# A change to a kernel

A Trainium2 kernel in Tile. Each change is traced through the code before it is run; then its result is given, and at the end why.

## The inputs

From the reference program:

~~~python
kernel_name = 'mk_adj_resnorm_d2_adj_512_c99611'
def setup_inputs(seed: int = 0):
    np.random.seed(seed)
    _w = jnp.asarray
    def _rec_inputs():
        import jax
        import jax.numpy as jnp
        _gk = jax.random.key(seed)
        x = -0.0002928 + 1 * jax.random.normal(jax.random.fold_in(_gk, 1), (128, 128, 512), jnp.float32)
        _a = jax.random.bernoulli(jax.random.fold_in(_gk, 2), 0.125, (128, 128, 128))
        adj = _a
        return x, adj
    x, adj = _rec_inputs()
    def _L0_gnn_setup():
        import jax, jax.numpy as jnp
        import numpy as np
        QUERY_DIM = 512
        HEADS = 4
        DIM_HEAD = 64
        INNER = HEADS * DIM_HEAD
        B, N = (4, 2048)
        key = jax.random.key(seed)
        ks = jax.random.split(key, 6)
        s = 1.0 / np.sqrt(QUERY_DIM)
        x = jax.random.normal(ks[0], (B, N, QUERY_DIM), dtype=jnp.float32)
        adjacency_mask = jax.random.randint(ks[1], (B, N, N), 0, 2) > 0
        Wq = jax.random.normal(ks[2], (QUERY_DIM, INNER), dtype=jnp.float32) * s
        Wk = jax.random.normal(ks[3], (QUERY_DIM, INNER), dtype=jnp.float32) * s
        Wv = jax.random.normal(ks[4], (QUERY_DIM, INNER), dtype=jnp.float32) * s
        Wo = jax.random.normal(ks[5], (INNER, QUERY_DIM), dtype=jnp.float32) * (1.0 / np.sqrt(INNER))
        bo = jnp.zeros((QUERY_DIM,), dtype=jnp.float32)
        return {'x': x, 'adjacency_mask': adjacency_mask, 'Wq': Wq, 'Wk': Wk, 'Wv': Wv, 'Wo': Wo, 'bo': bo}
    _L0_gnn_all = _L0_gnn_setup()
    _L0_gnn_in = {k: v for k, v in _L0_gnn_all.items() if k in ('Wq', 'Wk', 'Wv', 'Wo', 'bo', )}
    del _L0_gnn_all
    def _L1_gnn_setup():
        import jax, jax.numpy as jnp
        import numpy as np
        EMB = 512
        HEADS = 8
        HEAD_DIM = 64
        INNER = HEADS * HEAD_DIM
        B, S = (2, 2048)
        SCALE = HEAD_DIM ** (-0.5)
        MIN_SCORE = -1000000000.0
        LN_EPS = 1e-05
        key = jax.random.key(seed)
        ks = jax.random.split(key, 6)
        x = jax.random.normal(ks[0], (B, S, EMB), dtype=jnp.float32)
        graph_mask = jax.random.uniform(ks[1], (B, S, S)) < 0.05
        gamma = jnp.ones((EMB,), jnp.float32)
        beta = jnp.zeros((EMB,), jnp.float32)
        w_qkv = jax.random.normal(ks[2], (3 * INNER, EMB), jnp.float32) * EMB ** (-0.5)
        w_out = jax.random.normal(ks[3], (EMB, INNER), jnp.float32) * INNER ** (-0.5)
        b_out = jnp.zeros((EMB,), jnp.float32)
        return {'x': x, 'graph_mask': graph_mask, 'gamma': gamma, 'beta': beta, 'w_qkv': w_qkv, 'w_out': w_out, 'b_out': b_out}
    _L1_gnn_all = _L1_gnn_setup()
    _L1_gnn_in = {k: v for k, v in _L1_gnn_all.items() if k in ('gamma', 'beta', 'w_qkv', 'w_out', 'b_out', )}
    del _L1_gnn_all
    return {
        "x": x,
        "adj": adj,
        "L0_gnn_Wq": _L0_gnn_in["Wq"],
        "L0_gnn_Wk": _L0_gnn_in["Wk"],
        "L0_gnn_Wv": _L0_gnn_in["Wv"],
        "L0_gnn_Wo": _L0_gnn_in["Wo"],
        "L0_gnn_bo": _L0_gnn_in["bo"],
        "L1_gnn_gamma": _L1_gnn_in["gamma"],
        "L1_gnn_beta": _L1_gnn_in["beta"],
        "L1_gnn_w_qkv": _L1_gnn_in["w_qkv"],
        "L1_gnn_w_out": _L1_gnn_in["w_out"],
        "L1_gnn_b_out": _L1_gnn_in["b_out"],
    }
~~~

## The kernel

This version passes the check below.

~~~python
from contextlib import ExitStack
import numpy as np
import concourse.bass as bass
import concourse.tile as tile
from concourse import mybir
from concourse._compat import with_exitstack
from concourse.masks import make_identity
F32 = mybir.dt.float32
U8 = mybir.dt.uint8
AF = mybir.ActivationFunctionType
ALU = mybir.AluOpType
AX = mybir.AxisListType
PSUM = bass.MemoryType.PSUM
P = 128
D = 64
G = 2
EPS = 1e-5
NEG0 = -float(np.finfo(np.float32).max)
NEG1 = -1e9
SCALE = D ** -0.5
@with_exitstack
def kernel_body(ctx: ExitStack, tc: tile.TileContext, x, adj, wq, wk, wv, wo, bo,
                            gamma, beta, w_qkv, w_out, b_out, out):
    nc = tc.nc
    B, N, E = x.shape
    KC = E // P
    NG = B // G
    T = G * N
    INNER = (wq.shape[1], w_out.shape[1])
    HEADS = (INNER[0] // D, INNER[1] // D)
    const = ctx.enter_context(tc.tile_pool(name="const", bufs=1))
    one = ctx.enter_context(tc.tile_pool(name="one", bufs=1))
    two = ctx.enter_context(tc.tile_pool(name="two", bufs=2))
    three = ctx.enter_context(tc.tile_pool(name="three", bufs=3))
    six = ctx.enter_context(tc.tile_pool(name="six", bufs=6))
    dram = ctx.enter_context(tc.tile_pool(name="dram", bufs=2, space=bass.MemoryType.DRAM))
    ps_mm = ctx.enter_context(tc.tile_pool(name="ps_mm", bufs=4, space=PSUM))
    ps_st = ctx.enter_context(tc.tile_pool(name="ps_st", bufs=1, space=PSUM))
    ctx.enter_context(tc.manual_schedule())
    def mm_tile(name):
        return ps_mm.tile([P, 512], F32, tag="mm", name=name)
    later, latest = [], []
    def flush(what=later):
        while what:
            what.pop(0)()
    R, M = {}, {}
    spare = []
    def spare_rows(pool, tag, n):
        rows_n = pool.tile([P, n, E], F32, tag=tag, name=f"raw_{tag}_{len(spare)}")
        spare.extend(rows_n[:, i] for i in range(n))
    for i in range(4):
        spare_rows(six, "r", 2)
    for tag, n in (("qk1", 4), ("v1", 2), ("xT1", 2)):
        spare_rows(one, tag, n)
    def load(g):
        if g >= NG:
            return
        R[g] = six.tile([P, G, E], F32, tag="r", name=f"r_{g}")
        M[g] = six.tile([P, G, N], U8, tag="m", name=f"m_{g}")
        nc.sync.dma_start(R[g], x[g * G:(g + 1) * G].rearrange("b n e -> n b e"))
        nc.sync.dma_start(M[g], adj[g * G:(g + 1) * G].rearrange("b i j -> i b j"))
    load(0)
    ident = const.tile([P, P], F32, name="ident")
    make_identity(nc, ident)
    eye = const.tile([P, P], U8, name="eye")
    nc.vector.tensor_copy(eye, ident)
    mhalf = const.tile([P, 4], F32, name="mhalf")
    nc.gpsimd.memset(mhalf, -0.5)
    HF = INNER[0] // 2
    w0 = const.tile([P, KC, 2, 3, HF], F32, name="w0")
    ws0 = const.tile([P, 3, KC // 2, 3, HF], F32, name="ws0")
    for h in range(2):
        for i, w in enumerate((wq, wk, wv)):
            nc.sync.dma_start(w0[:, :, h, i, :], w[:, h * HF:(h + 1) * HF].rearrange("(c p) f -> p c f", p=P))
    load(1)
    wo0 = const.tile([P, INNER[0] // P, E], F32, name="wo0")
    nc.sync.dma_start(wo0, wo.rearrange("(c p) f -> p c f", p=P))
    bias0 = const.tile([P, E], F32, name="bias0")
    nc.sync.dma_start(bias0, bo[None, :].to_broadcast([P, E]))
    bias1 = const.tile([P, E], F32, name="bias1")
    nc.sync.dma_start(bias1, b_out[None, :].to_broadcast([P, E]))
    w1 = const.tile([P, KC, 3 * INNER[1]], F32, name="w1")
    wo1 = const.tile([P, INNER[1] // P, E], F32, name="wo1")
    gb_raw = const.tile([2 * KC, P], F32, name="gb_raw")
    gb = const.tile([P, 2 * KC], F32, name="gb")
    setup = []
    def load_transposed(dst, src, name, scaled=0):
        rows, cols = src.shape
        raws = []
        for r in range(rows // P):
            raw = spare.pop(0)
            nc.sync.dma_start(raw, src[r * P:(r + 1) * P, :])
            raws.append(raw)
        def part(r):
            raw = raws[r]
            pt = mm_tile(f"{name}t_{r}")
            for c in range(cols // P):
                nc.tensor.transpose(pt[:, c * P:(c + 1) * P], raw[:, c * P:(c + 1) * P], ident)
            to = dst[:, :, r * P:(r + 1) * P]
            pt = pt.rearrange("p (c f) -> p c f", f=P)
            if r * P < scaled:
                nc.scalar.activation(to, pt, AF.Copy, scale=SCALE)
            elif r % 2:
                nc.scalar.copy(to, pt)
            else:
                nc.vector.tensor_copy(to, pt)
        setup.extend(lambda r=r: part(r) for r in range(rows // P))
    nc.sync.dma_start(gb_raw[:KC], gamma.rearrange("(c p) -> c p", p=P))
    nc.sync.dma_start(gb_raw[KC:], beta.rearrange("(c p) -> c p", p=P))
    def turn_gamma_beta():
        pt = mm_tile("gb_t")
        nc.tensor.transpose(pt[:, :2 * KC], gb_raw, ident[:2 * KC, :2 * KC])
        nc.vector.tensor_copy(gb, pt[:, :2 * KC])
    I1 = INNER[1]
    KH = KC // 2
    w1qk = w1[:, :, :2 * I1].rearrange("p c (t h f) -> p c t h f", t=2, h=2)
    w1v = w1[:, :, 2 * I1:].rearrange("p c (h f) -> p c h f", h=2)
    wsqk = const.tile([P, 3, KH, 2, I1 // 2], F32, name="wsqk")
    wsv = const.tile([P, 3, KH, I1 // 2], F32, name="wsv")
    def weight_sums(w, ws):
        for c in range(KH):
            if w is w1qk:
                b11, b12 = w[:, c, :, 0], w[:, c, :, 1]
                b21, b22 = w[:, KH + c, :, 0], w[:, KH + c, :, 1]
            else:
                b11, b12 = w[:, c, 0], w[:, c, 1]
                b21, b22 = w[:, KH + c, 0], w[:, KH + c, 1]
            combine(b11, b12, b21, b22, ws[:, 0, c], ws[:, 1, c], ws[:, 2, c])
    def combine(b11, b12, b21, b22, t2, t3, t4):
        nc.vector.tensor_sub(t3, b22, b12)
        nc.vector.tensor_sub(b12, b12, b11)
        nc.vector.tensor_sub(t2, b22, b12)
        nc.vector.tensor_sub(t4, b21, t2)
    def weight_sums_0():
        combine(*(w0[:, c:c + KH, h].rearrange("p c t f -> p c (t f)") for c in (0, KH) for h in range(2)),
                *(ws0[:, i].rearrange("p c t f -> p c (t f)") for i in range(3)))
    WSO = tuple(const.tile([P, 3, i // P // 2, E // 2], F32, name=f"wso{l}") for l, i in enumerate(INNER))
    def weight_sums_out(l):
        hk = INNER[l] // P // 2
        w = (wo0, wo1)[l]
        combine(*(w[:, c:c + hk, h * E // 2:(h + 1) * E // 2] for c in (0, hk) for h in range(2)),
                *(WSO[l][:, i] for i in range(3)))
    load_transposed(w1, w_qkv, "w_qkv", scaled=INNER[1])
    setup.append(turn_gamma_beta)
    load_transposed(wo1, w_out, "w_out")
    WO = (wo0, wo1)
    RATIO, XT, QK, V, QKV = {}, {}, {}, {}, {}
    def put(t, name):
        scr = dram.tile(list(t.shape), F32, tag=name.split("_")[0], name=name)
        nc.sync.dma_start(scr, t)
        return scr
    def fetch(dst, scr):
        src = scr.rearrange("(a r) q x -> r q a x", r=32)
        for q in range(4):
            nc.sync.dma_start(dst[32 * q:32 * q + 32], src[:, q])
    SCR, RAW = {}, {}
    def turn(l, g):
        if not 0 <= g < NG:
            return
        t = one.tile([P, 4, G * KC * 32], F32, tag="turned_in", name=f"turned{l}_{g}")
        for b in range(G):
            nc.vector.transpose(t.rearrange("p a (b c i) -> p a b c i", b=G, c=KC)[:, :, b],
                                R[g][:, b].rearrange("p (c a i) -> p a c i", a=4, i=32))
        SCR[l] = put(t, f"scr{l}_{g}")
    def arrive(l, g):
        if not 0 <= g < NG:
            return
        RAW[l] = one.tile([P, 4, G, KC, 32], F32, tag="raw", name=f"raw{l}_{g}")
        fetch(RAW[l].rearrange("p a b c i -> p a (b c i)"), SCR[l])
    def transposed(g):
        xT = XT[0, g] = one.tile([P, KC, T], F32, tag="xT0", name=f"xT0_{g}")
        for b in range(G):
            pt = mm_tile(f"xt{g}_{b}")
            for c in range(KC):
                nc.tensor.transpose(pt[:, c * N:(c + 1) * N], R[g][:, b, c * P:(c + 1) * P], ident)
            (nc.scalar.copy, nc.vector.tensor_copy)[b](xT[:, :, b * N:(b + 1) * N],
                                                       pt.rearrange("p (c n) -> p c n", c=KC))
        sums(0, g)
    def in_order(g):
        if not 0 <= g < NG:
            return
        xT = XT[0, g] = one.tile([P, KC, T], F32, tag="xT0", name=f"xT0_{g}")
        for b in range(G):
            nc.scalar.copy(xT[:, :, b * N:(b + 1) * N].rearrange("p c (a j) -> p a c j", a=4),
                           RAW[0][:, :, b])
        sums(0, g)
    def finish(g, half):
        if not 0 <= g < NG:
            return
        raw = RAW[1]
        if half == 0:
            XT[1, g] = one.tile([P, KC, T], F32, tag="xT1", name=f"xT1_{g}")
        xT = XT[1, g]
        for c in range(half * KH, (half + 1) * KH):
            nc.scalar.activation(xT[:, c, :].rearrange("p (b a j) -> p b a j", b=G, a=4),
                                 raw[:, :, :, c, :].rearrange("p a b j -> p b a j"),
                                 AF.Identity, bias=gb[:, KC + c:KC + c + 1], scale=gb[:, c:c + 1])
        if half == 1:
            sums(1, g)
    def sums(l, g):
        xs = XS[l, g] = one.tile([P, 4, KH, N], F32, tag=f"xs{l}", name=f"xs{l}_{g}")
        halves_sums(xs, XT[l, g].rearrange("p (h c) (b n) -> p b h c n", h=2, b=2))
    def halves_sums(xs, a):
        s1, s2, s3, s4 = (xs[:, i] for i in range(4))
        for o, a0, a1, op in ((s1, a[:, 1, 0], a[:, 1, 1], ALU.add),
                              (s2, s1, a[:, 0, 0], ALU.subtract),
                              (s4, a[:, 0, 1], s2, ALU.subtract),
                              (s3, a[:, 0, 0], a[:, 1, 0], ALU.subtract)):
            nc.gpsimd.tensor_tensor(o, a0, a1, op=op)
    XS, ACC, EV = {}, {}, {}
    INTO = {1: ("a", True), 2: ("c", True), 6: ("a", False), 5: ("f", True), 7: ("a", False),
            4: ("a", False), 3: ("f", False)}
    def product(kind, g, i):
        if not 0 <= g < NG:
            return
        xT = XT[1, g].rearrange("p (h c) (b n) -> p b h c n", h=2, b=2)
        xs = XS[1, g]
        left = {1: xT[:, 0, 0], 2: xT[:, 0, 1], 3: xs[:, 3], 4: xT[:, 1, 1], 5: xs[:, 0],
                6: xs[:, 1], 7: xs[:, 2]}[i]
        w, ws = (w1qk, wsqk) if kind == "qk" else (w1v, wsv)
        def right(c):
            return {1: lambda: w[:, c, :, 0] if kind == "qk" else w[:, c, 0],
                    2: lambda: w[:, KH + c, :, 0] if kind == "qk" else w[:, KH + c, 0],
                    3: lambda: w[:, KH + c, :, 1] if kind == "qk" else w[:, KH + c, 1],
                    4: lambda: ws[:, 2, c], 5: lambda: w[:, c, :, 1] if kind == "qk" else w[:, c, 1],
                    6: lambda: ws[:, 0, c], 7: lambda: ws[:, 1, c]}[i]()
        which, first = INTO[i]
        if first and which == "c":
            ACC[kind, which] = mm_tile(f"{kind}{which}_{g}")
        elif first:
            ACC[kind, which] = ps_st.tile([P, 512], F32, tag=which, name=f"{kind}{which}_{g}")
        acc = ACC[kind, which]
        if kind == "qk":
            todo = [(acc[:, (t * 2 + j) * P:(t * 2 + j + 1) * P], right(c)[:, t, j * P:(j + 1) * P],
                     left[:, c], c) for t in range(2) for j in range(2) for c in range(KH)]
        else:
            todo = [(acc[:, :I1 // 2], left[:, c], right(c), c) for c in range(KH)]
        for n, (o, lhsT, rhs, c) in enumerate(todo):
            nc.tensor.matmul(o, lhsT, rhs, start=first and n == 0, stop=n == len(todo) - 1,
                             skip_group_check=True)
        taken(kind, g, i, acc)
    def taken(kind, g, i, acc):
        if i == 1:
            if kind == "qk":
                QK[1, g] = one.tile([P, 2 * I1 // P, T], F32, tag="qk1", name=f"qk1_{g}")
            else:
                V[1, g] = one.tile([P, G, I1], F32, tag="v1", name=f"v1_{g}")
        n = 512 if kind == "qk" else I1 // 2
        src = acc[:, :n]
        def whole(b, h):
            if kind == "qk":
                return QK[1, g].rearrange("p (t h j) n -> p t h j n", t=2, h=2)[:, :, h, :, b * N:(b + 1) * N]
            return V[1, g][:, b, h * n:(h + 1) * n]
        def like(ap, b, h):
            return ap.rearrange("p (t j n) -> p t j n", t=2, j=2) if kind == "qk" else ap
        if i in (1, 5, 6):
            e = one.tile([P, 512], F32, tag=f"e{i}", name=f"e{kind}{i}_{g}")[:, :n]
            EV[kind, i] = e
            nc.scalar.copy(e, src)
        elif i == 4:
            nc.scalar.copy(whole(1, 0), like(src, 1, 0))
        elif i in (2, 3, 7):
            b, h, e = {2: (0, 0, 1), 3: (0, 1, 6), 7: (1, 1, 5)}[i]
            nc.vector.tensor_add(whole(b, h), like(src, b, h), like(EV[kind, e], b, h))
    def product_0(g, *which):
        if not 0 <= g < NG:
            return
        xT = XT[0, g].rearrange("p (h c) (b n) -> p b h c n", h=2, b=2)
        xs = XS[0, g]
        for i in which:
            left = {1: xT[:, 0, 0], 2: xT[:, 0, 1], 3: xs[:, 3], 4: xT[:, 1, 1], 5: xs[:, 0],
                    6: xs[:, 1], 7: xs[:, 2]}[i]
            right = {1: w0[:, :KH, 0], 2: w0[:, KH:, 0], 3: w0[:, KH:, 1], 4: ws0[:, 2],
                     5: w0[:, :KH, 1], 6: ws0[:, 0], 7: ws0[:, 1]}[i]
            bank, first = INTO[i]
            if i == 1:
                QKV[g] = two.tile([P, G, 2, 3, P], F32, tag="qkv0", name=f"qkv0_{g}")
            if first and bank == "c":
                ACC[0, bank] = mm_tile(f"c0_{g}")
            elif first:
                ACC[0, bank] = ps_st.tile([P, 512], F32, tag=f"{bank}0", name=f"{bank}0_{g}")
            acc = ACC[0, bank]
            todo = [(t, c) for t in range(3) for c in range(KH)]
            for n, (t, c) in enumerate(todo):
                lhsT, rhs = (right[:, c, t], left[:, c]) if t < 2 else (left[:, c], right[:, c, t])
                nc.tensor.matmul(acc[:, t * P:(t + 1) * P], lhsT, rhs, start=first and n == 0,
                                 stop=n == len(todo) - 1, skip_group_check=True)
            src = acc[:, :3 * P]
            def whole(b, h):
                return QKV[g][:, b, h].rearrange("p t n -> p (t n)")
            if i in (1, 5, 6):
                EV[0, i] = one.tile([P, 3 * P], F32, tag=f"e0_{i}", name=f"e0_{i}_{g}")
                nc.scalar.copy(EV[0, i], src)
            elif i == 4:
                nc.scalar.copy(whole(1, 0), src)
            else:
                b, h, e = {2: (0, 0, 1), 3: (0, 1, 6), 7: (1, 1, 5)}[i]
                nc.vector.tensor_add(whole(b, h), src, EV[0, e])
    def out_product(l, g, *which):
        if not 0 <= g < NG:
            return
        aT, so = AT[l, g], SO[l, g]
        hk = INNER[l] // P // 2
        w, ws = WO[l], WSO[l]
        EH = E // 2
        for i in which:
            left = {1: aT[:, 0, :hk], 2: aT[:, 0, hk:], 3: so[:, 3], 4: aT[:, 1, hk:], 5: so[:, 0],
                    6: so[:, 1], 7: so[:, 2]}[i]
            right = {1: w[:, :hk, :EH], 2: w[:, hk:, :EH], 3: w[:, hk:, EH:], 4: ws[:, 2],
                     5: w[:, :hk, EH:], 6: ws[:, 0], 7: ws[:, 1]}[i]
            bank, first = INTO[i]
            if first and bank == "c":
                ACC["o", bank] = mm_tile(f"oc{l}_{g}")
            elif first:
                ACC["o", bank] = ps_st.tile([P, 512], F32, tag=(bank, f"{bank}0")[l], name=f"o{bank}{l}_{g}")
            acc = ACC["o", bank][:, :EH]
            for c in range(hk):
                nc.tensor.matmul(acc, left[:, c], right[:, c], start=first and c == 0, stop=c == hk - 1,
                                 skip_group_check=True)
            b, h = {1: (0, 0), 2: (0, 0), 6: (0, 1), 3: (0, 1), 5: (1, 1), 7: (1, 1), 4: (1, 0)}[i]
            part = R[g][:, b, h * EH:(h + 1) * EH]
            nc.vector.tensor_add(part, acc, part)
    SM, SUM, NMAX, PT, AT, SO = {}, {}, {}, {}, {}, {}
    def members(k):
        s, b = divmod(k, G)
        return [(l, g, b) for l, g in ((0, s - 1), (1, s - 3)) if 0 <= g < NG]
    def scores(k):
        both = members(k)
        made = []
        for l, g, b in both:
            H_ = HEADS[l]
            ps = [mm_tile(f"sc{l}_{g}_{b}_{s}").rearrange("p (k n) -> p k n", n=N) for s in range(2)]
            t = slice(b * N, (b + 1) * N)
            for h in range(H_):
                r = slice((h % 2) * D, (h % 2 + 1) * D)
                if l == 0:
                    q_, k_ = (QKV[g][r, b, h // 2, i, :] for i in range(2))
                else:
                    q_, k_ = (QK[1, g][r, i * H_ // 2 + h // 2, t] for i in range(2))
                nc.tensor.matmul(ps[h % 2][:, h // 2, :], q_, k_, start=True, stop=True)
            made.append((l, g, b, ps))
        return made
    def with_self(g):
        if 0 <= g < NG:
            nc.vector.tensor_tensor(M[g], M[g], eye[:, None, :].to_broadcast([P, G, N]), op=ALU.max)
    def masked(made, layer):
        for l, g, b, ps in made:
            if l != layer:
                continue
            K = HEADS[l] // 2
            mask = M[g][:, b, :]
            sm = two.tile([P, 2, K, N], F32, tag=f"sm{l}", bufs=1, name=f"sm{l}_{g}_{b}")
            nc.gpsimd.memset(sm, (NEG0, NEG1)[l])
            for s in range(2):
                nc.vector.copy_predicated(sm[:, s], mask[:, None, :].to_broadcast([P, K, N]),
                                          ps[s][:, :K, :])
            nmax = three.tile([P, 2, K], F32, tag=f"nmax{l}", name=f"nmax{l}_{g}_{b}")
            nc.vector.tensor_reduce(nmax, sm, AX.X, ALU.max, negate=True)
            total = three.tile([P, 2, K], F32, tag=f"total{l}", name=f"total{l}_{g}_{b}")
            SM[l, g, b], SUM[l, g, b], NMAX[l, g, b] = sm, total, nmax
    def exps(l, k):
        b = k % G
        g = k // G - (1, 3)[l]
        if not 0 <= g < NG:
            return
        K = HEADS[l] // 2
        sm, nmax, total = SM[l, g, b], NMAX.pop((l, g, b)), SUM[l, g, b]
        for s in range(2):
            for k in range(K):
                nc.scalar.activation(sm[:, s, k, :], sm[:, s, k, :], AF.Exp, bias=nmax[:, s, k:k + 1],
                                     accum_out=total[:, s, k:k + 1])
    def normalised(k):
        for l, g, b in members(k):
            K = HEADS[l] // 2
            sm = SM[l, g, b]
            rec = three.tile([P, 2, K], F32, tag=f"rec{l}", name=f"rec{l}_{g}_{b}")
            nc.vector.reciprocal(rec, SUM.pop((l, g, b)))
            nc.gpsimd.tensor_tensor(sm, sm, rec[:, :, :, None].to_broadcast([P, 2, K, N]),
                                    op=ALU.mult)
    def blocks(k, *layers):
        both = members(k)
        if not both:
            return
        slots = {0: (0, HEADS[0]), 1: (HEADS[0], HEADS[0] + HEADS[1])}
        if 0 in layers:
            SCR["t"] = (one.tile([P, 4, sum(HEADS), 32], F32, tag="turned", name=f"turned_{k}"),
                        one.tile([P, 4, sum(HEADS), 32], F32, tag="pT", bufs=2, name=f"pT_{k}"))
        t, pT = SCR["t"]
        for l, g, b in both:
            if l in layers:
                lo, hi = slots[l]
                sm = SM.pop((l, g, b)).rearrange("p s k (q r) -> p q (s k) r", r=32)
                nc.vector.transpose(t[:, :, lo:hi, :], sm)
                PT[l, g, b] = pT[:, :, lo:hi, :]
        if 1 in layers:
            lo, hi = slots[both[0][0]][0], slots[both[-1][0]][1]
            t, pT = (u[:, :, lo:hi, :].rearrange("p a h i -> p a (h i)") for u in (t, pT))
            SCR["p"] = pT, put(t, f"scrp{hi - lo}_{k}")
    def blocks_direct(k):
        for l, g, b in members(k):
            K = HEADS[l] // 2
            sm = SM.pop((l, g, b))
            pT = one.tile([P, 4, sum(HEADS), 32], F32, tag="pT", bufs=2, name=f"pT_{k}")
            PT[l, g, b] = pT[:, :, :2 * K, :]
            for s in range(2):
                pt = mm_tile(f"pt_{k}_{s}")
                for kk in range(K):
                    nc.tensor.transpose(pt[:, kk * N:(kk + 1) * N], sm[:, s, kk, :], ident)
                (nc.scalar.copy, nc.vector.tensor_copy)[s](
                    pT[:, :, s * K:(s + 1) * K, :].rearrange("p a h r -> p h a r"),
                    pt.rearrange("p (h a r) -> p h a r", h=K, a=4))
    def probs_arrive(k):
        if members(k):
            fetch(*SCR["p"])
    def attend(s):
        for l, g in ((0, s - 2), (1, s - 4)):
            if not 0 <= g < NG:
                continue
            K = HEADS[l] // 2
            aT = AT[l, g] = one.tile([P, G, K, N], F32, tag=f"aT{l}", name=f"aT{l}_{g}")
            for b in range(G):
                pT = PT.pop((l, g, b))
                if l == 1 or b == 0:
                    pm = mm_tile(f"av{l}_{g}_{b}").rearrange("p (k n) -> p k n", n=N)
                for h in range(HEADS[l]):
                    i, kk = h % 2, h // 2
                    o = pm[i * D:(i + 1) * D, (b * K if l == 0 else 0) + kk, :]
                    v = (QKV[g][:, b, kk, 2, i * D:(i + 1) * D] if l == 0
                         else V[1, g][:, b, h * D:(h + 1) * D])
                    nc.tensor.matmul(o.rearrange("p (a r) -> p a r", r=32), v, pT[:, :, i * K + kk, :],
                                     start=True, stop=True)
                if l == 1:
                    nc.scalar.copy(aT[:, b], pm)
                elif b == G - 1:
                    nc.scalar.copy(aT.rearrange("p b k n -> p (b k) n"), pm)
    def out_sums(l, g):
        if not 0 <= g < NG:
            return
        K = HEADS[l] // 2
        so = SO[l, g] = one.tile([P, 4, K // 2, N], F32, tag=("so", "xs0")[l], name=f"so{l}_{g}")
        halves_sums(so, AT[l, g].rearrange("p b (h c) n -> p b h c n", h=2))
    def addend(l, g):
        if not 0 <= g < NG:
            return
        if l == 1:
            for b in range(G):
                nc.scalar.activation(R[g][:, b], R[g][:, b], AF.Copy, scale=RATIO[g][:, b:b + 1])
        nc.gpsimd.tensor_tensor(R[g], R[g], (bias0, bias1)[l][:, None, :].to_broadcast([P, G, E]),
                                op=ALU.add)
    MV = {}
    def stats(l, g, b):
        if not 0 <= g < NG:
            return
        if b == 0:
            MV[l, g] = two.tile([P, G, nc.vector.BN_AGGR_DIM], F32, tag="mv", name=f"mv{l}_{g}")
        st = three.tile([P, nc.vector.BN_STATS_DIM], F32, tag="st", name="st")
        nc.vector.bn_stats(st, R[g][:, b])
        nc.vector.bn_aggr(MV[l, g][:, b], st)
        if b == G - 1:
            roots(l, g)
    def power(l, g, var, n, plus, times=1.0):
        ve = two.tile([P, G], F32, tag=f"ve{n}", name=f"ve{l}{n}_{g}")
        nc.gpsimd.tensor_scalar(ve, var, times, plus, op0=ALU.mult, op1=ALU.add)
        root = two.tile([P, G], F32, tag=f"root{n}", name=f"root{l}{n}_{g}")
        nc.gpsimd.tensor_tensor(root, ve, mhalf[:, :G], op=ALU.pow)
        return ve, root
    def roots(l, g):
        mv = MV[l, g]
        if l == 0:
            ve1, root = power(l, g, mv[:, :, 1], 1, EPS * EPS, 1.0 + EPS)
        else:
            ve1, root = power(l, g, mv[:, :, 1], 1, EPS)
        shift = two.tile([P, G], F32, tag="shift", name=f"shift{l}_{g}")
        nc.gpsimd.tensor_tensor(shift, mv[:, :, 0], root, op=ALU.mult)
        nc.gpsimd.tensor_scalar_mul(shift, shift, -1.0)
        def ratios():
            ratio = RATIO[g] = three.tile([P, G], F32, tag="ratio", bufs=5, name=f"ratio_{g}")
            _, root0 = power(l, g, mv[:, :, 1], 0, EPS)
            nc.gpsimd.tensor_tensor(ratio, ve1, root, op=ALU.mult)
            nc.gpsimd.tensor_tensor(ratio, ratio, root0, op=ALU.mult)
        def norms():
            for b in range(G):
                nc.scalar.activation(R[g][:, b], R[g][:, b], AF.Identity, bias=shift[:, b:b + 1],
                                     scale=root[:, b:b + 1])
            if l == 1:
                nc.sync.dma_start(out[g * G:(g + 1) * G].rearrange("b n e -> n b e"), R[g])
        later.append(norms)
        if l == 0:
            latest.append(ratios)
    def p(kind, g, *which):
        for i in which:
            product(kind, g, i)
    def opening():
        transposed(0)
        nc.scalar.activation(w0[:, :, :, 0, :], w0[:, :, :, 0, :], AF.Copy, scale=SCALE)
        product_0(0, 1, 2)
        weight_sums_0()
        product_0(0, 5, 6, 3)
        made = scores(2)
        masked(made, 0)
        exps(0, 2)
        product_0(0, 7, 4)
        for _ in range(4):
            setup.pop(0)()
        load(2)
        normalised(2)
        transposed(1)
        blocks(2, 0, 1)
        probs_arrive(2)
        made = scores(3)
        masked(made, 0)
        exps(0, 3)
        product_0(1, 1, 5)
        for _ in range(4):
            setup.pop(0)()
        normalised(3)
        blocks(3, 0, 1)
        probs_arrive(3)
        turn(0, 2)
        weight_sums_out(0)
        product_0(1, 2, 6, 3)
        while setup:
            setup.pop(0)()
        product_0(1, 7, 4)
        arrive(0, 2)
        weight_sums(w1qk, wsqk)
        weight_sums(w1v, wsv)
        weight_sums_out(1)
        in_order(2)
    def step(s):
        k = 2 * s
        load(s + 1)
        made = scores(k)
        masked(made, 0)
        masked(made, 1)
        exps(0, k)
        addend(0, s - 2)
        if s == NG + 3:
            addend(1, s - 4)
        with_self(s - 2)
        p("qk", s - 3, 4)
        product_0(s, 1)
        attend(s)
        exps(1, k)
        out_sums(0, s - 2)
        product_0(s, 5, 2)
        out_product(0, s - 2, 1, 5, 2)
        if s < NG:
            normalised(k)
            addend(1, s - 4)
        out_product(0, s - 2, 6)
        product_0(s, 6)
        if s < NG:
            blocks(k, 0)
        out_product(0, s - 2, 3, 7)
        stats(0, s - 2, 0)
        product_0(s, 3)
        out_product(0, s - 2, 4)
        stats(0, s - 2, 1)
        product_0(s, 7)
        p("v", s - 3, 1, 5)
        if s >= NG:
            normalised(k)
            if s < NG + 3:
                addend(1, s - 4)
            blocks(k, 0)
        blocks(k, 1)
        p("v", s - 3, 2)
        flush()
        turn(1, s - 2)
        arrive(1, s - 2)
        probs_arrive(k)
        k += 1
        made = scores(k)
        masked(made, 0)
        p("v", s - 3, 6)
        product_0(s, 4)
        exps(0, k)
        masked(made, 1)
        exps(1, k)
        p("v", s - 3, 3)
        out_sums(1, s - 4)
        flush(latest)
        out_product(1, s - 4, 1, 5, 2)
        p("v", s - 3, 7)
        out_product(1, s - 4, 6, 3)
        finish(s - 2, 0)
        p("v", s - 3, 4)
        normalised(k)
        turn(0, s + 1)
        finish(s - 2, 1)
        out_product(1, s - 4, 7)
        stats(1, s - 4, 0)
        if s < NG + 2:
            blocks(k, 0, 1)
        else:
            blocks_direct(k)
        arrive(0, s + 1)
        if s < NG + 2:
            probs_arrive(k)
        p("qk", s - 2, 1)
        out_product(1, s - 4, 4)
        stats(1, s - 4, 1)
        p("qk", s - 2, 2, 5, 6)
        in_order(s + 1)
        flush()
        p("qk", s - 2, 3, 7)
    opening()
    for s in range(2, NG + 4):
        step(s)
_INS = ['x', 'adj', 'L0_gnn_Wq', 'L0_gnn_Wk', 'L0_gnn_Wv', 'L0_gnn_Wo', 'L0_gnn_bo', 'L1_gnn_gamma',
        'L1_gnn_beta', 'L1_gnn_w_qkv', 'L1_gnn_w_out', 'L1_gnn_b_out']
_OUTS = [((128, 128, 512), 'float32')]
def kernel(**inputs):
    import numpy as _np
    import concourse.bacc as _bacc
    import concourse.tile as _tile
    from concourse import mybir as _mybir
    from concourse.bass_utils import run_bass_kernel_spmd as _run
    nc = _bacc.Bacc("TRN2", target_bir_lowering=False, num_devices=1)
    arrays, args = {}, []
    for name in _INS:
        a = _np.ascontiguousarray(inputs[name])
        arrays[f"in_{name}_dram"] = a
        args.append(nc.dram_tensor(f"in_{name}_dram", a.shape, _mybir.dt.from_np(a.dtype), kind="ExternalInput").ap())
    for i, (shape, dtype) in enumerate(_OUTS):
        dt = _mybir.dt.from_np(_np.dtype(dtype))
        args.append(nc.dram_tensor(f"out_{i}_dram", shape, dt, kind="ExternalOutput").ap())
    with _tile.TileContext(nc) as tc:
        kernel_body(tc, *args)
    r = _run(nc, [arrays], core_ids=[0])
    got = tuple(r.results[0][f"out_{i}_dram"] for i in range(len(_OUTS)))
    return got[0]
~~~

## The check

Each version is built for the chip and then run in the instruction-level simulator with its race detector on. The run must end, and the outputs must be finite and agree with the reference within bounds. A version can fail by a data race, a semaphore race, a deadlock, NaN or inf, wrong values, a read of memory that it has not written, or a refusal by the build. The simulator fills memory that was never written with NaN and refuses most reads of bytes that still belong to an earlier tile. Tile gives a tile its slot at its first write; tiles of one tag take their slots in the order in which the code first writes them, while other ready work may be reordered; a deadlock over slots is found when the kernel is built. The race detector takes semaphore waits and drains, with what follows from them, as order. Queue order serves between TensorE's matmuls and transposes, except in the row-tile case below; on another engine it does not order a compute instruction's write after an earlier compute instruction's read, whatever the distance. It also counts as data races, when nothing orders them, two engines on one PSUM bank and 32-partition quadrant, reads included; two matmuls from different row tiles of one tiling mode into one bank and quadrant; and two Pool instructions in which different Q7 cores both read or both write the same 16 partitions, the cores being counted from each operand's start partition. A wait on an engine's compute instruction covers its earlier compute instructions. Most reads of SBUF or PSUM bytes last written under another tensor's name are refused, padding included.

## Change 1, to the kernel above

~~~diff
--- before.py
+++ after.py
@@ -127,9 +127,9 @@
                 b21, b22 = w[:, KH + c, 0], w[:, KH + c, 1]
             combine(b11, b12, b21, b22, ws[:, 0, c], ws[:, 1, c], ws[:, 2, c])
     def combine(b11, b12, b21, b22, t2, t3, t4):
-        nc.vector.tensor_sub(t3, b22, b12)
         nc.vector.tensor_sub(b12, b12, b11)
         nc.vector.tensor_sub(t2, b22, b12)
+        nc.vector.tensor_sub(t3, t2, b11)
         nc.vector.tensor_sub(t4, b21, t2)
     def weight_sums_0():
         combine(*(w0[:, c:c + KH, h].rearrange("p c t f -> p c (t f)") for c in (0, KH) for h in range(2)),
@@ -197,6 +197,20 @@
                                  AF.Identity, bias=gb[:, KC + c:KC + c + 1], scale=gb[:, c:c + 1])
         if half == 1:
             sums(1, g)
+    def finish_direct(g):
+        xT = XT[1, g] = one.tile([P, KC, T], F32, tag="xT1", name=f"xT1_{g}")
+        for b in range(G):
+            pt = mm_tile(f"ht{g}_{b}")
+            for c in range(KC):
+                nc.tensor.transpose(pt[:, c * N:(c + 1) * N], R[g][:, b, c * P:(c + 1) * P], ident)
+            for c in range(KC):
+                o, i = xT[:, c, b * N:(b + 1) * N], pt[:, c * N:(c + 1) * N]
+                scale, bias = gb[:, c:c + 1], gb[:, KC + c:KC + c + 1]
+                if b == 0:
+                    nc.scalar.activation(o, i, AF.Identity, bias=bias, scale=scale)
+                else:
+                    nc.vector.tensor_scalar(o, i, scale, bias, op0=ALU.mult, op1=ALU.add)
+        sums(1, g)
     def sums(l, g):
         xs = XS[l, g] = one.tile([P, 4, KH, N], F32, tag=f"xs{l}", name=f"xs{l}_{g}")
         halves_sums(xs, XT[l, g].rearrange("p (h c) (b n) -> p b h c n", h=2, b=2))
@@ -312,7 +326,8 @@
             if first and bank == "c":
                 ACC["o", bank] = mm_tile(f"oc{l}_{g}")
             elif first:
-                ACC["o", bank] = ps_st.tile([P, 512], F32, tag=(bank, f"{bank}0")[l], name=f"o{bank}{l}_{g}")
+                ACC["o", bank] = ps_st.tile([P, 512], F32, tag=(bank, f"{bank}0")[l == 1 or g >= NG - 2],
+                                          name=f"o{bank}{l}_{g}")
             acc = ACC["o", bank][:, :EH]
             for c in range(hk):
                 nc.tensor.matmul(acc, left[:, c], right[:, c], start=first and c == 0, stop=c == hk - 1,
@@ -395,7 +410,7 @@
         if 1 in layers:
             lo, hi = slots[both[0][0]][0], slots[both[-1][0]][1]
             t, pT = (u[:, :, lo:hi, :].rearrange("p a h i -> p a (h i)") for u in (t, pT))
-            SCR["p"] = pT, put(t, f"scrp{hi - lo}_{k}")
+            SCR["p", k] = pT, put(t, f"scrp{hi - lo}_{k}")
     def blocks_direct(k):
         for l, g, b in members(k):
             K = HEADS[l] // 2
@@ -411,7 +426,7 @@
                     pt.rearrange("p (h a r) -> p h a r", h=K, a=4))
     def probs_arrive(k):
         if members(k):
-            fetch(*SCR["p"])
+            fetch(*SCR.pop(("p", k)))
     def attend(s):
         for l, g in ((0, s - 2), (1, s - 4)):
             if not 0 <= g < NG:
@@ -492,103 +507,123 @@
             product(kind, g, i)
     def opening():
         transposed(0)
-        nc.scalar.activation(w0[:, :, :, 0, :], w0[:, :, :, 0, :], AF.Copy, scale=SCALE)
-        product_0(0, 1, 2)
+        for h in range(2):
+            nc.scalar.activation(w0[:, :, h, 0, :], w0[:, :, h, 0, :], AF.Copy, scale=SCALE)
+        product_0(0, 1)
         weight_sums_0()
-        product_0(0, 5, 6, 3)
+        product_0(0, 2, 5, 6, 3)
         made = scores(2)
         masked(made, 0)
         exps(0, 2)
         product_0(0, 7, 4)
+        normalised(2)
+        blocks(2, 0, 1)
+        made = scores(3)
+        masked(made, 0)
+        exps(0, 3)
         for _ in range(4):
             setup.pop(0)()
         load(2)
-        normalised(2)
         transposed(1)
-        blocks(2, 0, 1)
+        product_0(1, 1, 5)
+        normalised(3)
+        blocks(3, 0, 1)
         probs_arrive(2)
-        made = scores(3)
-        masked(made, 0)
-        exps(0, 3)
-        product_0(1, 1, 5)
+        probs_arrive(3)
         for _ in range(4):
             setup.pop(0)()
-        normalised(3)
-        blocks(3, 0, 1)
-        probs_arrive(3)
-        turn(0, 2)
-        weight_sums_out(0)
         product_0(1, 2, 6, 3)
         while setup:
             setup.pop(0)()
+        weight_sums_out(0)
         product_0(1, 7, 4)
-        arrive(0, 2)
-        weight_sums(w1qk, wsqk)
-        weight_sums(w1v, wsv)
-        weight_sums_out(1)
-        in_order(2)
+        transposed(2)
     def step(s):
         k = 2 * s
+        direct = s in (2, NG, NG + 1)
         load(s + 1)
         made = scores(k)
         masked(made, 0)
         masked(made, 1)
         exps(0, k)
         addend(0, s - 2)
-        if s == NG + 3:
-            addend(1, s - 4)
         with_self(s - 2)
         p("qk", s - 3, 4)
         product_0(s, 1)
         attend(s)
         exps(1, k)
         out_sums(0, s - 2)
+        if s >= NG:
+            out_sums(1, s - 4)
         product_0(s, 5, 2)
         out_product(0, s - 2, 1, 5, 2)
         if s < NG:
             normalised(k)
             addend(1, s - 4)
-        out_product(0, s - 2, 6)
-        product_0(s, 6)
-        if s < NG:
+            out_product(0, s - 2, 6)
+            product_0(s, 6)
             blocks(k, 0)
-        out_product(0, s - 2, 3, 7)
-        stats(0, s - 2, 0)
-        product_0(s, 3)
-        out_product(0, s - 2, 4)
-        stats(0, s - 2, 1)
-        product_0(s, 7)
-        p("v", s - 3, 1, 5)
-        if s >= NG:
+            out_product(0, s - 2, 3, 7)
+            stats(0, s - 2, 0)
+            product_0(s, 3)
+            out_product(0, s - 2, 4)
+            stats(0, s - 2, 1)
+            product_0(s, 7)
+            p("v", s - 3, 1)
+            blocks(k, 1)
+            p("v", s - 3, 2)
+            flush()
+            p("v", s - 3, 5)
+        else:
+            p("v", s - 3, 1)
+            out_product(0, s - 2, 6, 3)
+            p("v", s - 3, 2)
+            out_product(0, s - 2, 7)
+            stats(0, s - 2, 0)
+            p("v", s - 3, 5)
+            out_product(0, s - 2, 4)
+            stats(0, s - 2, 1)
             normalised(k)
             if s < NG + 3:
                 addend(1, s - 4)
-            blocks(k, 0)
-        blocks(k, 1)
-        p("v", s - 3, 2)
-        flush()
-        turn(1, s - 2)
-        arrive(1, s - 2)
-        probs_arrive(k)
+            flush()
+            blocks(k, 0, 1)
+        if not direct:
+            turn(1, s - 2)
+            arrive(1, s - 2)
         k += 1
         made = scores(k)
         masked(made, 0)
+        if s == 2:
+            weight_sums(w1qk, wsqk)
         p("v", s - 3, 6)
         product_0(s, 4)
+        if s >= NG:
+            p("v", s - 3, 3, 7, 4)
+        if direct:
+            finish_direct(s - 2)
         exps(0, k)
         masked(made, 1)
         exps(1, k)
-        p("v", s - 3, 3)
-        out_sums(1, s - 4)
+        if s < NG:
+            p("v", s - 3, 3)
+            out_sums(1, s - 4)
+        if s == NG + 2:
+            addend(1, NG - 1)
         flush(latest)
         out_product(1, s - 4, 1, 5, 2)
-        p("v", s - 3, 7)
+        if s < NG:
+            p("v", s - 3, 7)
         out_product(1, s - 4, 6, 3)
-        finish(s - 2, 0)
-        p("v", s - 3, 4)
+        if not direct:
+            finish(s - 2, 0)
+        if s < NG:
+            p("v", s - 3, 4)
         normalised(k)
         turn(0, s + 1)
-        finish(s - 2, 1)
+        probs_arrive(k - 1)
+        if not direct:
+            finish(s - 2, 1)
         out_product(1, s - 4, 7)
         stats(1, s - 4, 0)
         if s < NG + 2:
@@ -603,8 +638,12 @@
         stats(1, s - 4, 1)
         p("qk", s - 2, 2, 5, 6)
         in_order(s + 1)
-        flush()
+        if s != NG + 2:
+            flush()
         p("qk", s - 2, 3, 7)
+        if s == 2:
+            weight_sums(w1v, wsv)
+            weight_sums_out(1)
     opening()
     for s in range(2, NG + 4):
         step(s)
~~~

### Trace

1. Hunks in order.
- `combine`: `t3` is now `t2 - b11`, formed after `b12` is overwritten.
- `finish_direct` is new: mm-tag PSUM tiles, `xT1`, `gb`, then `sums(1, g)`.
- `out_product`: the bank tag index becomes `l == 1 or g >= NG - 2`.
- `SCR["p"]` is keyed by `k` and popped.
- `opening`: `w0` scaling is split by half, products, softmax and setup are reordered, and `transposed(2)` replaces turn/arrive/in_order of group 2.
- `step`: a `direct` flag for s in (2, 64, 65) (NG = 64), a separate branch for s >= NG, earlier `out_sums(1)` and `v 3,7,4`, a later `probs_arrive(k-1)`, `addend(1, NG-1)` at s = 66, no final flush at 66, and weight sums moved into s = 2.

2. Is `combine` still the same algebra? `b12' = b12 - b11`, `t2 = b22 - b12' = b22 - b12 + b11`, and `t2 - b11 = b22 - b12`. That is the old `t3` up to fp32 rounding. `t4 = b21 - t2` is unchanged, and `b11` is never overwritten. The values hold.

3. Opening. `product_0(0, 1)` reads `w0[:, :KH, 0]`, which is b11. Product 2 reads `w0[:, KH:, 0]`, which is b21. `weight_sums_0` alters only b12, so product 2 may follow it. Product 5 wants the altered b12 and still comes after. Both halves of the scaling precede the sums. `scores(2)` needs b = 0 of `QKV[0]`, written by products 2 and 3; `scores(3)` needs b = 1, written by 7 and 4, which are issued earlier. Order holds.

4. Spare rows. Tag `r` has 6 slots: R0, R1 and four spares holding raws 0..7. `load(2)` needs raws 0 and 1 released, and four `setup.pop(0)()` calls precede it. `transposed(1)` follows `product_0(0, 7, 4)`, and `transposed(2)` follows `product_0(1, 7, 4)`, so the single `xT0` and `xs0` slots have no pending reader issued later. All 17 setup entries run before the end, so `gb`, `w1` and `wo1` are filled.

5. Group 2 no longer uses `RAW[0]`. Who writes `XT[0, 2]`? `transposed(2)` does, through `name=f"xT0_{g}"`, from `R[2]`. Step 2 then runs `turn(0, 3)`, `arrive(0, 3)`, `in_order(3)`; no read of an absent `SCR[0]` occurs.

6. Weight sums at s = 2. `weight_sums(w1qk, wsqk)` comes before `p("qk", 0, 1)` and `p("qk", 0, 2, 5, 6)` at the end of that step. `weight_sums(w1v, wsv)` comes at its end, and the first `p("v", 0, ...)` is in step 3. `weight_sums_out(1)` precedes `out_product(1, 0, ...)` in step 4. `weight_sums_out(0)` precedes step 2. No product reads an unwritten sum.

7. `finish_direct` values. R must already be normalised. At s = 2, `stats(0, 0, 1)` queues `norms` and `flush()` runs before the call; at 64 and 65 the else branch also has `flush()` first. The tile gets `scale * x + bias` per feature partition, the same map as `finish`. `tensor_scalar` takes one PSUM tensor input and two fp32 [P,1] SBUF scalars, writing SBUF: legal by the Trainium skill's PSUM page (at most one PSUM tensor input on VectorE). Each `pt` bank is read by one engine only, and PE writes the other bank meanwhile.

8. Could `finish_direct` deadlock over slots? mm has 4 slots. At s = 64, `scores(129)` takes four: l0 for g = 63, l1 for g = 61. `masked(made, 0)` frees two; the l1 pair stays until `masked(made, 1)`, which comes later on VectorE. The two `ht` tiles fit the freed pair. At s = 65 only two score tiles exist, and the other two slots had earlier users already drained. At s = 2 no l1 tiles exist. The slot `xT1` needs `XT[1, s-3]` finished: `p("v", s - 3, 3, 7, 4)` is issued before for s >= NG, and `xs1` readers (3, 5, 6, 7) likewise. No cycle appears.

9. Bank tags. For s >= 64, `out_product(0, s-2)` has g >= 62, hence `a0`/`f0`, while `p("v", s-3, 1)` holds `a`. `product_0` returns for s >= 64, and its last `a0` use is in step 63. `out_product(1, 59, ..., 4)` also ends in step 63. Within step 64, `out_product(0, 62, 4)` precedes `out_product(1, 60, 1)`. At s = 63, g = 61 keeps `a`, closed by product 4 before `v 1`. Eight banks total (4 + 4), unchanged. Accumulation order in `a` remains 1, 6, 7, 4 and in `f` 5, 3, everywhere including the tail; e5 and e6 exist before 7 and 3.

10. `out_sums(1, s-4)` moved earlier for s >= 64. Its tag is `xs0`; the previous holder is step 63's `so1_59`, whose last reader `out_product(1, 59, 7)` has been issued, and `product_0` no longer runs. `AT[1, s-4]` comes from `attend(s)` just above. Closed for 64 through 67.

11. `probs_arrive(k - 1)` delayed. DRAM tag `scrp12`: put k, then fetch k, then put k+1, fetch k+1. `pT` has 2 slots: fetch k is pT_k's first write, followed by pT_{k+1}; readers are in `attend(s + 1)`. In the opening, puts 2 and 3 precede fetches 2 and 3. At s = 66 the fetch precedes `blocks_direct(133)`. At s = 67 `members` is empty, so nothing is popped. Each `SCR["p", k]` is set once by a call whose layers include 1.

12. `sm` tiles have one slot per layer. `masked(made, 1)` for k+1 needs `blocks` of k: `blocks(k, 1)` or `blocks(k, 0, 1)` is issued ahead in both branches. In the opening `blocks(2, 0, 1)` precedes `masked(made, 0)` of `scores(3)`.

13. Tail. `addend(1, 63)` at s = 66 needs `RATIO[63]`, set by `flush(latest)` in step 65, and comes after `finish_direct(63)` has read R. It is called once: at 67 the guard `s < NG + 3` excludes it. The skipped flush at 66 leaves norms(1, 62) queued; step 67's else-branch `flush()` runs it before `stats(1, 63)` allocates new `shift` and `root1` tiles. The last `flush()` at s = 67 writes group 63. Every output group is stored.

14. Engine cycle check around s = 64: PE `v 7` waits on ScalarE's e6 copy, `v 4` on VectorE's add, and both are issued before `finish_direct`'s work. Pool's `sums(1, g)` waits only on those copies, and `masked(made, 1)`'s memset follows it. The builder's own handling under `manual_schedule` is not shown.

15. Weighing: no fault found. The riskiest new access is `finish_direct` taking mm slots and the single `xT1` slot while l1 scores are held; it is closed by `masked(made, 0)` and by `p("v", s - 3, 3, 7, 4)` ahead of it. The forecast is that the version passes.

Verdict before the run: it passes the check (chance of passing: 87 in 100).

### Result

The version passed the check. It also gave the right result on a Trainium2 chip.

## Why change 1 passed

A near version deadlocked:

~~~text
DeadlockException: Deadlock detected!
Tile xT1_62_27713 (needed by I-27719, InstActivation from kernel.py::210) is waiting for a slot of tag 'xT1' of pool 'one' (bufs=1); all of that tag's slots are held by xT1_61_27411.
Tile oc1_60_27774 (needed by I-27775, InstMatmult from kernel.py::333) is waiting for a slot of tag 'mm' of pool 'ps_mm' (bufs=4); all of that tag's slots are held by ht62_0_27714, ht62_1_27723, sc1_61_1_0_27692, sc1_61_1_1_27693.
If the tiles on a line above must be live at the same time, raise bufs= for their tag or give some of them another tag.
  line 664, in kernel: with _tile.TileContext(nc) as tc:
~~~

From that version to this one:

~~~diff
--- before.py
+++ after.py
@@ -599,4 +599,6 @@
         p("v", s - 3, 6)
         product_0(s, 4)
+        if s >= NG:
+            p("v", s - 3, 3, 7, 4)
         if direct:
             finish_direct(s - 2)
@@ -604,6 +606,6 @@
         masked(made, 1)
         exps(1, k)
-        p("v", s - 3, 3)
         if s < NG:
+            p("v", s - 3, 3)
             out_sums(1, s - 4)
         if s == NG + 2:
@@ -611,9 +613,11 @@
         flush(latest)
         out_product(1, s - 4, 1, 5, 2)
-        p("v", s - 3, 7)
+        if s < NG:
+            p("v", s - 3, 7)
         out_product(1, s - 4, 6, 3)
         if not direct:
             finish(s - 2, 0)
-        p("v", s - 3, 4)
+        if s < NG:
+            p("v", s - 3, 4)
         normalised(k)
         turn(0, s + 1)
~~~

The tightest place is `finish_direct` at s = 64. Its first activation writes `xT1_62`, but tag `xT1` has one slot. That slot belongs to `xT1_61` until `v` product 4 for group 61, whose left operand is `xT[:, 1, 1]`, has run. The line `p("v", s - 3, 3, 7, 4)` under `if s >= NG:` puts that last reader before `finish_direct(s - 2)`. It also puts the `xs1` readers 3 and 7 before `sums(1, g)`.

The near version issued products 7 and 4 after `out_product(1, s - 4, 1, 5, 2)`. Its message closes the cycle. `xT1_62` waits for `xT1_61`; product 4, behind on TensorE, waits for `oc1_60`. All four `mm` slots are held: `ht62_0` and `ht62_1` cannot be drained without `xT1_62`, and the pair `sc1_61_1_0`, `sc1_61_1_1` waits for `masked(made, 1)`, issued after `finish_direct`.

The deciding rule comes from the check's slot rule and the message: the old tile's last reader must not stand behind a request that itself waits for the next tile of the one-slot tag. In the original kernel `finish(s - 2, 0)`, the first write of the new `xT1` tile, stood even before `p("v", s - 3, 4)`, yet this did no harm. It came after `out_product(1, s - 4, 6, 3)` and held no `ht` tiles, and `masked(made, 1)` was issued before the layer-1 out products, so TensorE could reach product 4 while ScalarE waited.

The trace in hindsight. Step 8 decided it: it counted four `mm` slots and named the single `xT1` slot with the early products that free it.

Step 11 is false where "DRAM tag `scrp12`" is carried into the opening: `members(2)` and `members(3)` hold layer 0 only, so `hi - lo` is 4 and the tag is `scrp4`. The tail with layer 1 alone uses `scrp8`.

Step 14 is false in "waits only on those copies": `sums(1, g)` also needs the single `xs1` slot, held until products 3 and 7 have read it.

Step 14 left the builder's handling under `manual_schedule` open; the pass settles that this order builds.

To carry over. When a new path takes PSUM slots and drains them into a tile of a one-slot tag, check that the old tile's last reader is issued before that path and before any later request for the same PSUM tag.
